# A change to a kernel

A Trainium2 kernel in raw Bass. Each change is traced through the code before it is run; then its result is given, and at the end why.

## The inputs

From the reference program:

~~~python
kernel_name = 'mk_lm_tower_d1_tok_ids1024_r4_9ceb83'
~~~

The reference program's inputs, by name, type and shape:

~~~text
x: int32 [8, 512]
L0_tok_W: float32 [50257, 256]
L0_tok_lora_A: float32 [8, 50257]
L0_tok_lora_B: float32 [256, 8]
L0_attn_W_Q: float32 [16, 256, 1]
L0_attn_W_K: float32 [16, 256, 1]
L0_attn_W_V: float32 [16, 256, 64]
L0_attn_W_O: float32 [256, 64, 16]
L0_ffn_W: float32 [256, 256]
L0_ffn_b: float32 [256]
L0_ffn_lora_down: float32 [4, 100]
L0_ffn_lora_up: float32 [50, 4]
L0_ffn_down_aux: float32 [100, 256]
L0_ffn_up_aux: float32 [256, 50]
~~~

## The kernel

This version passes the check below. Parts that the changes do not touch are left out, as marked.

~~~python
from contextlib import ExitStack
import concourse.bass as bass
from concourse import mybir
F32 = mybir.dt.float32
F32R = mybir.dt.float32r
I32 = mybir.dt.int32
ALU = mybir.AluOpType
ACT = mybir.ActivationFunctionType
P = 128
BATCHES = 8
C = 4
T = C * P
D = 256
KD = D // P
H = 16
E = 64
HE = H * E
PAIRS = HE // P
G = 4
HG = H // G
FEAT = 2
R = 8
COPIES = 4
QKV = HE + 2 * H
THIRD = QKV // 3
VLAST = HE - 2 * THIRD
# ... lines 27 to 33 left out
C_LO_K, C_LO_Q, C_HEAD, C_HALFPI = 3 * P, 3 * P + 1, 3 * P + 2, 3 * P + 2 + HG
C_EPS, C_POWER = C_HALFPI + 1, C_HALFPI + 2
N_CONST = C_POWER + 1
class Batch:
    def __init__(self, fixed, reg=None):
        self.fixed, self.reg = fixed, reg
        self.parity = fixed % 2
    def __add__(self, n):
        return Batch(self.fixed + n, self.reg)
    def times(self, n, k=0):
        v = self.fixed * n + k
        return v if self.reg is None else self.reg * (2 * n) + v
def done(b, per, k):
    return b.times(per, k)
# ... lines 48 to 50 left out
def tower(nc, idx, table, wqkv, wo, wff, ld_t, lu_t, da, ua_t, lb_t, bias, consts, out):
    with ExitStack() as ctx:
# ... lines 53 to 56 left out
        cst = sb("cst", [P, N_CONST])
# ... lines 58 to 62 left out
        wqkv_hi, wqkv_lo = (sb(f"wqkv_{n}", [P, KD, QKV], F32R) for n in ("hi", "lo"))
# ... lines 64 to 70 left out
        h1 = sb("h1", [P, 2, C, D])
        h2 = sb("h2", [P, C, D])
        y1, y2 = sb("y1", [P, C, D]), sb("y2", [P, C, D])
        y1_hi, y1_lo = (sb(f"y1_{n}", [P, KD, T], F32R) for n in ("hi", "lo"))
        y2_hi, y2_lo = (sb(f"y2_{n}", [P, KD, T], F32R) for n in ("hi", "lo"))
        ln = [sb(f"ln{i}", [P, C, 6]) for i in (1, 2)]
        ln_mv = [sb(f"ln_mv{i}", [P, C, 2]) for i in (1, 2)]
        ln_ve = [sb(f"ln_ve{i}", [P, C]) for i in (1, 2)]
        ln_rstd = [sb(f"ln_rstd{i}", [P, C]) for i in (1, 2)]
        V = sb("V", [P, C, HE])
        th = sb("th", [P, C, 2 * H])
# ... lines 82 to 91 left out
        wts = sb("wts", [P, 2, H, P])
        st_mask = sb("st_mask", [P, HG, E])
        st_hi = sb("st_hi", [P, HG * E], F32R)
        st = sb("st", [P, HG * E], F32R)
        at_hi, at_lo = (sb(f"at_{n}", [P, PAIRS, C, P], F32R) for n in ("hi", "lo"))
        outb = sb("outb", [P, 2, C, D])
        raw_qkv = V[:, :, :].rearrange("p c n -> p (c n)")[:, 0:KD * QKV].rearrange("p (k n) -> p k n", k=KD)
        raw = wts[:, :, :, :].rearrange("p a h t -> p (a h t)")
        raw_wo = raw[:, 0:PAIRS * D].rearrange("p (k n) -> p k n", k=PAIRS)
        raw_ff = raw[:, PAIRS * D:(PAIRS + KD) * D].rearrange("p (k n) -> p k n", k=KD)
        small = h2[:, :, :]
        raw_da, raw_ua, raw_lb, low2 = (small[:, i, :] for i in range(4))
# ... lines 104 to 112 stand in the diff
        s_cst, s_idx, s_wqkv, s_wo, s_small = (sem(n) for n in ("cst_loaded", "idx_loaded", "wqkv_loaded", "wo_loaded", "small_loaded"))
        s_zero, s_low, s_whi, s_wdone, s_lb2, s_lbhi = (
            sem(n) for n in ("zeros_ready", "low_rank_mm", "w_hi_ready", "w_ready", "lb2_ready", "lb_hi_ready"))
        s_lowc, s_wff, s_lbs = sem("low_rank_copied"), sem("wff_whole"), sem("lb_stack_ready")
        s_idxc = sem("idx_copied")
        s_gather = [sem(f"gathered{i}") for i in range(2)]
        s_arep, s_atp, s_ahi, s_ast, s_lora, s_h1 = (
            sem(n) for n in ("a_rep_ready", "a_turned", "a_hi_ready", "a_stack_ready", "lora_mm", "h1_ready"))
        s_stats = [sem(f"ln{i}_stats") for i in (1, 2)]
        s_mv = [sem(f"ln{i}_mean_var") for i in (1, 2)]
        s_ve = [sem(f"ln{i}_var_eps") for i in (1, 2)]
        s_rstd = [sem(f"ln{i}_rstd") for i in (1, 2)]
        s_y = [sem(f"y{i}_ready") for i in (1, 2)]
        s_ytp = [sem(f"y{i}_turned") for i in (1, 2)]
        s_yhi = [sem(f"y{i}_hi_ready") for i in (1, 2)]
        s_ylo = [sem(f"y{i}_lo_ready") for i in (1, 2)]
        s_vmm, s_vev, s_fk, s_fq, s_cumk = (
            sem(n) for n in ("qkv_mm", "qkv_copied", "k_features", "q_features", "k_sums_mm"))
        s_krep, s_prod, s_den, s_rden, s_fqn, s_qrep = (
            sem(n) for n in ("k_rep_ready", "den_products", "den_ready", "rden_ready", "fqn_ready", "q_rep_ready"))
        s_ktp, s_khi, s_kmix, s_kgrp = (sem(n) for n in ("k_turned", "k_hi_ready", "k_mix_ready", "k_group_ready"))
        s_qtp, s_qhi, s_qmix, s_qhead, s_qgrp = (
            sem(n) for n in ("q_turned", "q_hi_ready", "q_mix_ready", "q_head_ready", "q_group_ready"))
        s_wmm, s_wts, s_at = sem("weights_mm"), sem("weights_masked"), sem("attention_mm")
        s_stmm, s_stm, s_sthi, s_st = (
            sem(n) for n in ("state_mm", "state_masked", "state_hi_ready", "state_ready"))
        s_athi, s_atlo = sem("at_hi_ready"), sem("at_lo_ready")
        s_omm, s_h2, s_h2b, s_ffmm, s_out = (
# ... lines 141 to 176 left out
        def _(pool):
            def gather(b, fresh=False):
                if not fresh:
                    pool.wait_ge(s_h1, done(b + -2, 2, 2))
                nc.gpsimd.tensor_copy(idx_cur[:, b.parity, :], idx_sb[:, bass.ds(b.times(C), C)]).then_inc(s_idxc, 1)
                pool.wait_ge(s_idxc, done(b, 1, 1))
                nc.gpsimd.tensor_tensor(idx_seen[:, :], idx_cur[:, b.parity, :], idx_cur[:, b.parity, :], ALU.add)
                for c in range(C):
                    pool.indirect_dma_start(
                        out=emb[:, b.parity, c, :], out_offset=None, in_=table,
                        in_offset=bass.IndirectOffsetOnAxis(ap=idx_cur[:, b.parity, c:c + 1], axis=0),
                    ).then_inc(s_gather[b.parity], 16)
            def add_bias(b):
                pool.wait_ge(s_h2, done(b, 2, 2))
                pool.wait_ge(s_stored[b.parity], done_parity(b, 16, 16))
# ... lines 192 to 223 stand in the diff
                return nc.tensor.matmul(*args, skip_group_check=True, **kw)
            def split_mm(dst, lhs, rhs, slabs):
                n = 0
                for k in range(slabs):
                    for x, w in ((0, 0), (1, 0), (0, 1)):
                        last = mm(dst, lhs(x, k), rhs(w, k), start=(n == 0), stop=(n == 3 * slabs - 1))
                        n += 1
                return last
            def low_rank():
                pe.wait_ge(s_small, 16 * SMALL_LOADS)
                mm(misc[0:4, 0:D], raw_ld[0:100, 0:4], raw_da[0:100, :], start=True, stop=True).then_inc(s_low, 1)
                pe.wait_ge(s_lowc, 1)
                mm(misc[0:50, 0:D], raw_lu[0:4, 0:50], low1[0:4, :], start=True, stop=True).then_inc(s_low, 1)
# ... lines 237 to 241 left out
            def turn(src):
                for c in range(C):
                    last = nc.tensor.transpose(misc[:, c * P:(c + 1) * P], src(c), ident)
                return last
            def turn_a(b):
# ... lines 247 to 256 stand in the diff
                last.then_inc(s_lora, 1)
            def turn_y(which, y, b, pair):
                pe.wait_ge(s_y[which], done(b, 2, pair + 1))
                for i in range(2):
                    for k in range(KD):
                        j = k * 2 + i
# ... lines 263 to 287 stand in the diff
                    last.then_inc(s_omm, 1)
            def k_sums(b):
                pe.wait_ge(s_fk, done(b, 1, 1))
                mm(misc[:, 0:C * H * FEAT], causal, fk[:, :, :].rearrange("p c n -> p (c n)"), start=True, stop=False)
                n = H * FEAT
                for c in range(C - 1):
                    later = C - 1 - c
                    last = mm(misc[:, (c + 1) * n:C * n].rearrange("p (c n) -> p c n", n=n), ones,
                              fk[:, c, :].unsqueeze(1).to_broadcast([P, later, n]), start=False, stop=(c == C - 2))
# ... lines 297 to 303 stand in the diff
                turn(lambda c: q_rep[:, c, :]).then_inc(s_qtp, 1)
            def weights(b, c, g):
                n = c * G + g
                if n == 0:
                    pe.wait_ge(s_kgrp, done(b, 1, 1))
                    pe.wait_ge(s_qhead, done(b, 1, 1))
                if n >= 2:
                    pe.wait_ge(s_wts, done(b, C * G, n - 1))
# ... lines 312 to 329 stand in the diff
                    pe.wait_ge(s_stm, done(b, C - 1, c))
                for g in range(G):
                    last = mm(state_ps[32 * g:32 * (g + 1), :], k_rep[:, c, 32 * g:32 * (g + 1)],
                              V[:, c, g * HG * E:(g + 1) * HG * E], start=(c == 0), stop=True,
                              tile_position=(0, 32 * g))
                last.then_inc(s_stmm, 1)
            def attend(b, c, g):
                pe.wait_ge(s_wts, done(b, C * G, c * G + g + 1))
# ... lines 338 to 408 stand in the diff
                    heads_free(b, c, first)
                    if c > 0:
# ... lines 411 to 453 stand in the diff
                                         bias=cst[:, C_HALFPI:C_HALFPI + 1])
                    nc.scalar.activation(pairs[:, :, :, 1], th[:, :, o:o + H], ACT.Sin,
                                         scale=QUARTER_PI).then_inc(ready, 1)
            def hi_of_misc(turned, ready, mixed_before):
                act.wait_ge(*turned)
                if mixed_before is not None:
                    act.wait_ge(*mixed_before)
                copy(round_hi[:, :], misc).then_inc(ready, 1)
            def k_groups(b):
                act.wait_ge(s_kmix, done(b, 1, 1))
# ... lines 464 to 467 left out
            def q_groups(b):
                act.wait_ge(s_qmix, done(b, 1, 1))
# ... lines 470 to 473 left out
            def y_hi(which, hi, b, pair):
                act.wait_ge(s_ytp[which], done(b, 2, pair + 1))
                copy(hi[:, :, 2 * pair * P:2 * (pair + 1) * P], misc.rearrange("p (k t) -> p k t", k=KD))\
                    .then_inc(s_yhi[which], 1)
            def state_hi(b, c):
                act.wait_ge(s_stm, done(b, C - 1, c + 1))
# ... lines 480 to 486 stand in the diff
            copy(wqkv_hi[:, :, :], raw_qkv).then_inc(s_whi, 1)
            act.wait_ge(s_wo, 16)
            copy(wo_hi[:, :, :], raw_wo).then_inc(s_whi, 1)
            act.wait_ge(s_low, 1)
            copy(low1[0:4, :], misc[0:4, 0:D]).then_inc(s_lowc, 1)
            act.wait_ge(s_low, 2)
            copy(low2[0:50, :], misc[0:50, 0:D]).then_inc(s_lowc, 1)
            act.wait_ge(s_lb2, 1)
            copy(round_hi[:, 0:D], lb2).then_inc(s_lbhi, 1)
# ... lines 496 to 526 stand in the diff
            y_hi(1, y2_hi, e, 1)
        @block.vector
        def _(dve):
            tt = nc.vector.tensor_tensor
            def stack(dst, hi, whole, lo_rows):
# ... lines 532 to 539 stand in the diff
            def a_to_stack(b):
                dve.wait_ge(s_ahi, done(b, 1, 1))
                stack(a_stack[:, :], round_hi[:, :], misc, lo_k).then_inc(s_ast, 1)
            def add_lora(b, pair):
# ... lines 544 to 568 stand in the diff
                tt(lo[:, :, t], misc.rearrange("p (k t) -> p k t", k=KD), hi[:, :, t].bitcast(F32),
                   ALU.subtract).then_inc(s_ylo[which], 1)
            def k_copies(b):
                dve.wait_ge(s_fk, done(b, 1, 1))
                nc.vector.tensor_copy(
                    k_rep[:, :, :].rearrange("p c (g n x) -> p (c g) n x", g=G, n=COPIES),
                    fk[:, :, :].rearrange("p c (g x) -> p (c g) x", g=G).unsqueeze(2)
                    .to_broadcast([P, C * G, COPIES, HG * FEAT])).then_inc(s_krep, 1)
            def q_over_den(b):
# ... lines 578 to 580 left out
                tt(flat(prod), flat(fq), misc[:, 0:C * H * FEAT], ALU.mult).then_inc(s_prod, 1)
                dve.wait_ge(s_prod, done(b, 1, 1))
# ... lines 583 to 591 left out
                nc.vector.tensor_copy(
                    q_rep[:, :, :].rearrange("p c (g n x) -> p (c g) n x", g=G, n=COPIES),
                    fqn[:, :, :].rearrange("p c (g x) -> p (c g) x", g=G).unsqueeze(2)
                    .to_broadcast([P, C * G, COPIES, HG * FEAT])).then_inc(s_qrep, 1)
            def k_to_mix(b, first):
                dve.wait_ge(s_khi, done(b, 1, 1))
                if not first:
                    dve.wait_ge(s_kgrp, done(b + -1, 1, 1))
                stack(k_mix[:, :], round_hi[:, :], misc, lo_k).then_inc(s_kmix, 1)
            def q_to_mix(b, first):
                dve.wait_ge(s_qhi, done(b, 1, 1))
                if not first:
                    dve.wait_ge(s_qgrp, done(b + -1, 1, 1))
                stack(q_mix[:, :], round_hi[:, :], misc, lo_q).then_inc(s_qmix, 1)
            def q_heads(b):
                dve.wait_ge(s_qmix, done(b, 1, 1))
                for h in range(HG):
                    last = nc.vector.tensor_scalar(q_head[:, h, :], q_mix[:, :], cst[:, C_HEAD + h:C_HEAD + h + 1],
                                                   None, ALU.mult)
# ... lines 611 to 618 stand in the diff
                n = c * G + g
                dve.wait_ge(s_wmm, done(b, C * G, n + 1))
                if c >= 2:
                    dve.wait_ge(s_at, done(b, C * G, n - 2 * G + 1))
                tt(wts[:, c % 2, g * HG:(g + 1) * HG, :], ps[:, 5 + n % 2, :].rearrange("p (h t) -> p h t", t=P),
                   causal.unsqueeze(1).to_broadcast([P, HG, P]), ALU.mult).then_inc(s_wts, 1)
            def mask_state(b, c):
                dve.wait_ge(s_stmm, done(b, C - 1, c + 1))
                tt(st_mask[:, :, :], state_ps.rearrange("p (h e) -> p h e", e=E),
                   cst[:, C_HEAD:C_HEAD + HG].unsqueeze(2).to_broadcast([P, HG, E]), ALU.mult).then_inc(s_stm, 1)
            def state_to_stack(b, c):
                dve.wait_ge(s_sthi, done(b, C - 1, c + 1))
# ... lines 631 to 637 stand in the diff
                if pair == 0:
                    dve.wait_ge(s_h2b, done(b, 1, 1))
                o = outb[:, b.parity, 2 * pair:2 * pair + 2, :]
                tt(o, o, misc_pair, ALU.add).then_inc(s_out, 1)
            nc.vector.memset(h2[:, :, :], 0.0).then_inc(s_zero, 1)
# ... lines 643 to 645 left out
            b0 = Batch(0)
# ... lines 647 to 650 left out
            tt(raw_ff, raw_ff, misc_pair, ALU.add).then_inc(s_wff, 1)
            dve.wait_ge(s_lbhi, 1)
            stack(lb_stack[:, :], round_hi[:, 0:D], lb2, lo_q).then_inc(s_lbs, 1)
            for n, (lo, whole, hi) in enumerate(((wqkv_lo, raw_qkv, wqkv_hi), (wo_lo, raw_wo, wo_hi),
                                                 (wff_lo, raw_ff, wff_hi))):
                dve.wait_ge(s_whi, n + 1)
                tt(lo[:, :, :], whole, hi[:, :, :].bitcast(F32), ALU.subtract).then_inc(s_wdone, 1)
            a_copies(b0)
# ... lines 659 to 729 stand in the diff
    row = np.arange(P)
    a[:, C_CAUSAL:C_CAUSAL + P] = row[:, None] <= row[None, :]
    a[:, C_ONES:C_ONES + P] = 1
    a[:, C_IDENT:C_IDENT + P] = np.eye(P)
    copy = row // (HG * FEAT) % COPIES
# ... lines 735 to 742 left out
def kernel(x, L0_tok_W, L0_tok_lora_A, L0_tok_lora_B, L0_attn_W_Q, L0_attn_W_K, L0_attn_W_V, L0_attn_W_O,
# ... lines 744 to 763 left out
    arrays, args = {}, []
    for name, a in layout.items():
        a = np.ascontiguousarray(a)
        arrays[f"in_{name}"] = a
        args.append(nc.dram_tensor(f"in_{name}", a.shape, mybir.dt.from_np(a.dtype), kind="ExternalInput").ap())
    args.append(nc.dram_tensor("out_h", (BATCHES * T, D), F32, kind="ExternalOutput").ap())
# ... lines 770 to 772 left out
~~~

## The check

Each version is built for the chip and then run in the instruction-level simulator with its race detector on. The run must end, and the outputs must be finite and agree with the reference within bounds. A version can fail by a data race, a semaphore race, a deadlock, NaN or inf, wrong values, a read of memory that it has not written, or a refusal by the build. The simulator fills memory that was never written with NaN and refuses most reads of bytes that still belong to an earlier tile.

## Change 1, to the kernel above

~~~diff
--- before.py
+++ after.py
@@ -104,9 +104,10 @@
         small_b = y2[:, :, :]
         raw_ld, raw_lu, low1, lb2 = (small_b[:, i, :] for i in range(4))
         ps = ctx.enter_context(nc.psum_tensor("ps", [P, 8, 512], F32))
-        heads_ps = [ps[:, 0:2, :].rearrange("p a (b t) -> p (a b) t", t=P),
-                    ps[:, 3:5, :].rearrange("p a (b t) -> p (a b) t", t=P)]
-        proj_ps = [ps[:, 3 + i, :].rearrange("p (c n) -> p c n", n=D) for i in range(2)]
+        heads_ps = ps[:, 0:2, :].rearrange("p a (b t) -> p (a b) t", t=P)
+        proj_ps = [ps[:, 4 - i, :].rearrange("p (c n) -> p c n", n=D) for i in range(2)]
+        def third_ps(c, j):
+            return ps[:, 3 + (1 + 3 * c + j) % 2, 0:THIRD]
         state_ps = ps[:, 2, 0:HG * E]
         misc = ps[:, 7, :]
         misc_pair = misc.rearrange("p (c n) -> p c n", n=D)
@@ -192,32 +193,40 @@
                 nc.gpsimd.tensor_tensor(outb[:, b.parity, :, :], h2[:, :, :],
                                         bias_sb[:, :].unsqueeze(1).to_broadcast([P, C, D]),
                                         ALU.add).then_inc(s_h2b, 1)
-            def norm_rstd(which, b):
-                pool.wait_ge(s_mv[which], done(b, 1, 1))
-                cols = [cst[:, i:i + 1].to_broadcast([P, C]) for i in (C_EPS, C_POWER)]
-                nc.gpsimd.tensor_tensor(ln_ve[which][:, :], ln_mv[which][:, :, 1], cols[0],
+            def norm_rstd(which, b, pair):
+                pool.wait_ge(s_mv[which], done(b, 2, pair + 1))
+                c = slice(2 * pair, 2 * pair + 2)
+                cols = [cst[:, i:i + 1].to_broadcast([P, 2]) for i in (C_EPS, C_POWER)]
+                nc.gpsimd.tensor_tensor(ln_ve[which][:, c], ln_mv[which][:, c, 1], cols[0],
                                         ALU.add).then_inc(s_ve[which], 1)
-                pool.wait_ge(s_ve[which], done(b, 1, 1))
-                nc.gpsimd.tensor_tensor(ln_rstd[which][:, :], ln_ve[which][:, :], cols[1],
+                pool.wait_ge(s_ve[which], done(b, 2, pair + 1))
+                nc.gpsimd.tensor_tensor(ln_rstd[which][:, c], ln_ve[which][:, c], cols[1],
                                         ALU.pow).then_inc(s_rstd[which], 1)
             pool.wait_ge(s_idx, 16)
             b0 = Batch(0)
             gather(b0, fresh=True)
             pool.wait_ge(s_small, 16 * SMALL_LOADS)
             pool.wait_ge(s_cst, 16)
-            norm_rstd(0, b0)
+            norm_rstd(0, b0, 0)
+            norm_rstd(0, b0, 1)
             def run(b, first, last):
+                prev, nxt = b + -1, b + 1
                 if not last:
-                    gather(b + 1, fresh=first)
-                if not first:
-                    add_bias(b + -1)
-                    norm_rstd(1, b + -1)
+                    gather(nxt, fresh=first)
+                if not first:
+                    add_bias(prev)
                 if not last:
-                    norm_rstd(0, b + 1)
+                    norm_rstd(0, nxt, 0)
+                if not first:
+                    norm_rstd(1, prev, 0)
+                    norm_rstd(1, prev, 1)
+                if not last:
+                    norm_rstd(0, nxt, 1)
             iterations(pool, run)
             e = Batch(BATCHES - 1)
             add_bias(e)
-            norm_rstd(1, e)
+            norm_rstd(1, e, 0)
+            norm_rstd(1, e, 1)
         @block.tensor
         def _(pe):
             def mm(*args, **kw):
@@ -247,10 +256,7 @@
                 pe.wait_ge(s_arep, done(b, 1, 1))
                 turn(lambda c: a_rep[:, c, :]).then_inc(s_atp, 1)
             def lora(b, pair):
-                if pair == 0:
-                    pe.wait_ge(s_ast, done(b, 1, 1))
-                else:
-                    pe.wait_ge(s_h1, done(b, 2, 1))
+                pe.wait_ge(s_ast, done(b, 1, 1))
                 for i in range(2):
                     t = (2 * pair + i) * P
                     last = mm(misc_pair[:, i, :], a_stack[:, t:t + P], lb_stack[:, :], start=(i == 0), stop=True)
@@ -263,25 +269,27 @@
                         last = nc.tensor.transpose(misc[:, j * P:(j + 1) * P], y[:, 2 * pair + i, k * P:(k + 1) * P],
                                                    ident)
                 last.then_inc(s_ytp[which], 1)
-            def qkv(b, first):
-                parts = (y1_hi, y1_lo)
-                w = (wqkv_hi, wqkv_lo)
-                for c in range(C):
-                    if c % 2 == 0:
-                        pe.wait_ge(s_ylo[0], done(b, 2, c // 2 + 1))
-                    for j in range(3):
-                        if c > 0:
-                            pe.wait_ge(s_vev, done(b, 3 * C, 3 * (c - 1) + j + 1))
-                        elif not first and j < 2:
-                            pe.wait_ge(s_atlo, done(b + -1, C, 3))
-                        elif not first:
-                            pe.wait_ge(s_stm, done(b + -1, C - 1, C - 1))
-                        split_mm(ps[:, j, 0:THIRD], lambda x, k: parts[x][:, k, c * P:(c + 1) * P],
-                                 lambda x, k: w[x][:, k, j * THIRD:(j + 1) * THIRD], KD).then_inc(s_vmm, 1)
+            def qkv(b, c, j, fresh=None):
+                parts, w = (y1_hi, y1_lo), (wqkv_hi, wqkv_lo)
+                n = 3 * c + j
+                if n in (0, 6):
+                    pe.wait_ge(s_ylo[0], done(b, 2, c // 2 + 1))
+                if n >= 2:
+                    pe.wait_ge(s_vev, done(b, 3 * C, n - 1))
+                elif b.reg is None and b.fixed == 1:
+                    pe.wait_ge(s_vev, done(b + -1, 3 * C, 3 * C - 1 + n))
+                elif b.reg is not None or b.fixed > 0:
+                    pe.wait_ge(s_h2, done(b + -2, 2, n + 1))
+                split_mm(third_ps(c, j), lambda x, k: parts[x][:, k, c * P:(c + 1) * P],
+                         lambda x, k: w[x][:, k, j * THIRD:(j + 1) * THIRD], KD).then_inc(s_vmm, 1)
             def out_proj(b, c):
                 parts, w = (at_hi, at_lo), (wo_hi, wo_lo)
-                if c == 0:
-                    pe.wait_ge(s_atlo, done(b, C, C))
+                pe.wait_ge(s_atlo, done(b, C, c + 1))
+                if c % 2 == 0:
+                    if b.reg is not None or b.fixed < BATCHES - 1:
+                        pe.wait_ge(s_vev, done(b + 1, 3 * C, 3 * C - 1 + c // 2))
+                    else:
+                        pe.wait_ge(s_h2, done(b + -1, 2, c // 2 + 1))
                 last = split_mm(proj_ps[c // 2][:, c % 2, :], lambda x, k: parts[x][:, k, c, :],
                                 lambda x, k: w[x][:, k, :], PAIRS)
                 if c % 2 == 1:
@@ -297,7 +305,6 @@
                 last.then_inc(s_cumk, 1)
             def turn_k(b):
                 pe.wait_ge(s_krep, done(b, 1, 1))
-                pe.wait_ge(s_prod, done(b, 1, 1))
                 turn(lambda c: k_rep[:, c, :]).then_inc(s_ktp, 1)
             def turn_q(b):
                 pe.wait_ge(s_qrep, done(b, 1, 1))
@@ -312,18 +319,16 @@
                 mm(ps[:, 5 + n % 2, :].rearrange("p (h t) -> p h t", t=P), k_group[:, g, c * P:(c + 1) * P],
                    q_head[:, :, c * P:(c + 1) * P], start=True, stop=True).then_inc(s_wmm, 1)
             def heads_free(b, c, first):
-                if c == 0:
-                    pe.wait_ge(s_vev, done(b, 3 * C, 3 * C))
-                elif c == 1 and not first:
-                    pe.wait_ge(s_h2, done(b + -1, 2, 2))
-                elif c >= 2:
-                    pe.wait_ge(s_atlo, done(b, C, c - 1))
+                if c > 0:
+                    pe.wait_ge(s_atlo, done(b, C, c))
+                elif not first:
+                    pe.wait_ge(s_atlo, done(b + -1, C, C))
             def cross(b, c):
                 pe.wait_ge(s_st, done(b, C - 1, c))
                 if c == 1:
                     pe.wait_ge(s_qgrp, done(b, 1, 1))
                 for i in range(PAIRS):
-                    mm(heads_ps[c % 2][:, i, :], st[:, (i % 2) * P:(i % 2 + 1) * P],
+                    mm(heads_ps[:, i, :], st[:, (i % 2) * P:(i % 2 + 1) * P],
                        q_group[:, i // 2, c * P:(c + 1) * P], start=(i % 4 == 0), stop=False)
             def state(b, c):
                 if c > 0:
@@ -338,71 +343,86 @@
                 for h in range(g * HG, (g + 1) * HG):
                     half = slice(64 * (h % 2), 64 * (h % 2) + 64)
                     opens = c == 0 and h % 8 < 2
-                    last = mm(heads_ps[c % 2][half, h // 2, :], V[:, c, h * E:(h + 1) * E], wts[:, c % 2, h, :],
+                    last = mm(heads_ps[half, h // 2, :], V[:, c, h * E:(h + 1) * E], wts[:, c % 2, h, :],
                               start=opens, stop=(h % 8 >= 6))
                 last.then_inc(s_at, 1)
             def ffn(b, pair):
                 parts, w = (y2_hi, y2_lo), (wff_hi, wff_lo)
-                if pair == 0:
-                    pe.wait_ge(s_ylo[1], done(b, 2, 2))
-                else:
-                    pe.wait_ge(s_out, done(b, 2, 1))
+                pe.wait_ge(s_ylo[1], done(b, 2, pair + 1))
                 for i in range(2):
                     t = (2 * pair + i) * P
                     last = split_mm(misc_pair[:, i, :], lambda x, k: parts[x][:, k, t:t + P],
                                     lambda x, k: w[x][:, k, :], KD)
                 last.then_inc(s_ffmm, 1)
+            misc_read = []
+            def with_misc(step, *args, until):
+                if misc_read:
+                    pe.wait_ge(*misc_read.pop())
+                step(*args)
+                misc_read.append(until)
+            def do_turn_a(b):
+                with_misc(turn_a, b, until=(s_ast, done(b, 1, 1)))
+            def do_lora(b, pair):
+                with_misc(lora, b, pair, until=(s_h1, done(b, 2, pair + 1)))
+            def do_turn_y(which, y, b, pair):
+                with_misc(turn_y, which, y, b, pair, until=(s_ylo[which], done(b, 2, pair + 1)))
+            def do_ffn(b, pair):
+                with_misc(ffn, b, pair, until=(s_out, done(b, 2, pair + 1)))
             pe.wait_ge(s_cst, 16)
             low_rank()
+            misc_read.append((s_wff, 1))
+            b0 = Batch(0)
+            do_turn_a(b0)
+            pe.wait_ge(s_lbs, 1)
+            for pair in range(2):
+                do_lora(b0, pair)
+            for pair in range(2):
+                do_turn_y(0, y1, b0, pair)
             pe.wait_ge(s_wdone, 3)
-            b0 = Batch(0)
-            turn_a(b0)
-            lora(b0, 0)
-            lora(b0, 1)
-            pe.wait_ge(s_h1, done(b0, 2, 2))
-            turn_y(0, y1, b0, 0)
-            pe.wait_ge(s_ylo[0], done(b0, 2, 1))
-            turn_y(0, y1, b0, 1)
-            def slot(b, c, second, first, last):
-                if c == 0 and not last:
-                    if not second:
-                        lora(b + 1, 0)
-                    else:
-                        lora(b + 1, 1)
-                if c == 1 and not first:
-                    if not second:
-                        pe.wait_ge(s_h1, done(b + 1, 2, 2)) if not last else pe.wait_ge(s_qmix, done(b, 1, 1))
-                    else:
-                        pe.wait_ge(s_ylo[1], done(b + -1, 2, 1))
-                    turn_y(1, y2, b + -1, int(second))
-                if c == 2 and not first:
-                    ffn(b + -1, int(second))
-                if c == 3 and not last:
-                    if second:
-                        pe.wait_ge(s_ylo[0], done(b + 1, 2, 1))
-                    elif not first:
-                        pe.wait_ge(s_out, done(b + -1, 2, 2))
-                    else:
-                        pe.wait_ge(s_h1, done(b + 1, 2, 2))
-                    turn_y(0, y1, b + 1, int(second))
+            for c in range(C - 1):
+                for j in range(3):
+                    qkv(b0, c, j)
+            def between(b, c, g, first, last):
+                prev, nxt = b + -1, b + 1
+                if not last:
+                    if (c, g) == (0, 1):
+                        do_lora(nxt, 1)
+                    if (c, g) == (0, 3):
+                        do_turn_y(0, y1, nxt, 0)
+                    if c > 0 and g == 1:
+                        qkv(nxt, c - 1, 0)
+                    if (c, g) == (2, 1):
+                        do_turn_y(0, y1, nxt, 1)
+                    if c > 0 and g == 3:
+                        qkv(nxt, c - 1, 1)
+                        qkv(nxt, c - 1, 2)
+                if not first:
+                    if (c, g) == (1, 3):
+                        do_turn_y(1, y2, prev, 0)
+                    if (c, g) == (2, 3):
+                        do_turn_y(1, y2, prev, 1)
+                    if (c, g) == (3, 1):
+                        do_ffn(prev, 0)
+                    if (c, g) == (3, 3):
+                        do_ffn(prev, 1)
             def run(b, first, last):
-                qkv(b, first)
-                if not first:
-                    out_proj(b + -1, 0)
-                    out_proj(b + -1, 1)
-                pe.wait_ge(s_ylo[0], done(b, 2, 2))
-                k_sums(b)
-                if not first:
-                    out_proj(b + -1, 2)
-                turn_k(b)
-                if not first:
-                    out_proj(b + -1, 3)
-                pe.wait_ge(s_kmix, done(b, 1, 1))
+                prev = b + -1
+                for j in range(3):
+                    qkv(b, C - 1, j)
+                if not first:
+                    out_proj(prev, 0)
+                with_misc(k_sums, b, until=(s_prod, done(b, 1, 1)))
+                if not first:
+                    out_proj(prev, 1)
+                with_misc(turn_k, b, until=(s_kmix, done(b, 1, 1)))
+                if not first:
+                    out_proj(prev, 2)
+                with_misc(turn_q, b, until=(s_qmix, done(b, 1, 1)))
+                if not first:
+                    out_proj(prev, 3)
                 if not last:
-                    turn_a(b + 1)
-                    pe.wait_ge(s_ast, done(b + 1, 1, 1))
-                turn_q(b)
-                pe.wait_ge(s_qmix, done(b, 1, 1))
+                    do_turn_a(b + 1)
+                    do_lora(b + 1, 0)
                 weights(b, 0, 0)
                 weights(b, 0, 1)
                 for c in range(C):
@@ -411,43 +431,36 @@
                         cross(b, c)
                     if c < C - 1:
                         state(b, c)
-                    weights(b, c, 2)
-                    attend(b, c, 0)
-                    weights(b, c, 3)
-                    attend(b, c, 1)
-                    slot(b, c, False, first, last)
-                    if c < C - 1:
-                        weights(b, c + 1, 0)
-                    attend(b, c, 2)
-                    if c < C - 1:
-                        weights(b, c + 1, 1)
-                    attend(b, c, 3)
-                    slot(b, c, True, first, last)
+                    for g in range(G):
+                        if g < 2:
+                            weights(b, c, g + 2)
+                        elif c < C - 1:
+                            weights(b, c + 1, g - 2)
+                        attend(b, c, g)
+                        between(b, c, g, first, last)
+                pe.wait_ge(*misc_read.pop())
             iterations(pe, run)
             e = Batch(BATCHES - 1)
             for c in range(C):
                 out_proj(e, c)
-            turn_y(1, y2, e, 0)
-            pe.wait_ge(s_ylo[1], done(e, 2, 1))
-            turn_y(1, y2, e, 1)
-            ffn(e, 0)
-            ffn(e, 1)
+            for pair in range(2):
+                do_turn_y(1, y2, e, pair)
+            for pair in range(2):
+                do_ffn(e, pair)
         @block.scalar
         def _(act):
             def copy(dst, src):
                 return nc.scalar.activation(dst, src, ACT.Copy)
-            def v_copy(b, c):
-                for j in range(3):
-                    act.wait_ge(s_vmm, done(b, 3 * C, 3 * c + j + 1))
-                    if j < 2:
-                        copy(V[:, c, j * THIRD:(j + 1) * THIRD], ps[:, j, 0:THIRD]).then_inc(s_vev, 1)
-                    else:
-                        copy(V[:, c, 2 * THIRD:HE], ps[:, 2, 0:VLAST])
-                        nc.scalar.activation(th[:, c, :], ps[:, 2, VLAST:THIRD], ACT.Tanh).then_inc(s_vev, 1)
+            def v_copy(b, c, j):
+                act.wait_ge(s_vmm, done(b, 3 * C, 3 * c + j + 1))
+                src = third_ps(c, j)
+                if j < 2:
+                    copy(V[:, c, j * THIRD:(j + 1) * THIRD], src).then_inc(s_vev, 1)
+                else:
+                    copy(V[:, c, 2 * THIRD:HE], src[:, 0:VLAST])
+                    nc.scalar.activation(th[:, c, :], src[:, VLAST:THIRD], ACT.Tanh).then_inc(s_vev, 1)
             def features(b):
                 act.wait_ge(s_vev, done(b, 3 * C, 3 * C))
-                if not (b.reg is None and b.fixed == 0):
-                    act.wait_ge(s_qrep, done(b + -1, 1, 1))
                 for f, ready, o in ((fk, s_fk, H), (fq, s_fq, 0)):
                     pairs = f[:, :, :].rearrange("p c (h f) -> p c h f", f=FEAT)
                     nc.scalar.activation(pairs[:, :, :, 0], th[:, :, o:o + H], ACT.Sin, scale=QUARTER_PI,
@@ -480,7 +493,7 @@
                 copy(st_hi[:, :], st_mask[:, :, :].rearrange("p h e -> p (h e)")).then_inc(s_sthi, 1)
             def heads_hi(b, c):
                 act.wait_ge(s_at, done(b, C * G, (c + 1) * G))
-                copy(at_hi[:, :, c, :], heads_ps[c % 2]).then_inc(s_athi, 1)
+                copy(at_hi[:, :, c, :], heads_ps).then_inc(s_athi, 1)
             act.wait_ge(s_cst, 16)
             nc.scalar.activation(rden[:, 0:1], cst[:, 0:1], ACT.Silu)
             act.wait_ge(s_wqkv, 16)
@@ -496,31 +509,38 @@
             act.wait_ge(s_wff, 1)
             copy(wff_hi[:, :, :], raw_ff).then_inc(s_whi, 1)
             b0 = Batch(0)
-            hi_of_misc((s_atp, 1), s_ahi, (s_wdone, 3))
+            hi_of_misc((s_atp, 1), s_ahi, (s_lbs, 1))
             y_hi(0, y1_hi, b0, 0)
             y_hi(0, y1_hi, b0, 1)
+            for c in range(C - 1):
+                for j in range(3):
+                    v_copy(b0, c, j)
             def run(b, first, last):
-                for c in range(C):
-                    v_copy(b, c)
+                prev, nxt = b + -1, b + 1
+                for j in range(3):
+                    v_copy(b, C - 1, j)
                 features(b)
                 hi_of_misc((s_ktp, done(b, 1, 1)), s_khi, (s_ast, done(b, 1, 1)))
                 k_groups(b)
+                hi_of_misc((s_qtp, done(b, 1, 1)), s_qhi, (s_kmix, done(b, 1, 1)))
                 if not last:
-                    hi_of_misc((s_atp, done(b + 1, 1, 1)), s_ahi, (s_kmix, done(b, 1, 1)))
-                hi_of_misc((s_qtp, done(b, 1, 1)), s_qhi, (s_ast, done(b + 1, 1, 1)) if not last else None)
+                    hi_of_misc((s_atp, done(nxt, 1, 1)), s_ahi, (s_qmix, done(b, 1, 1)))
                 q_groups(b)
                 for c in range(C):
                     if c < C - 1:
                         state_hi(b, c)
-                    if c == 1 and not first:
-                        y_hi(1, y2_hi, b + -1, 0)
-                    if c == 3 and not last:
-                        y_hi(0, y1_hi, b + 1, 0)
+                    if c > 0 and not last:
+                        v_copy(nxt, c - 1, 0)
+                    if c == 2 and not last:
+                        y_hi(0, y1_hi, nxt, 1)
                     heads_hi(b, c)
-                    if c == 1 and not first:
-                        y_hi(1, y2_hi, b + -1, 1)
-                    if c == 3 and not last:
-                        y_hi(0, y1_hi, b + 1, 1)
+                    if c == 0 and not last:
+                        y_hi(0, y1_hi, nxt, 0)
+                    if c > 0 and not last:
+                        v_copy(nxt, c - 1, 1)
+                        v_copy(nxt, c - 1, 2)
+                    if c in (1, 2) and not first:
+                        y_hi(1, y2_hi, prev, c - 1)
             iterations(act, run)
             e = Batch(BATCHES - 1)
             y_hi(1, y2_hi, e, 0)
@@ -532,8 +552,6 @@
                 return nc.vector.scalar_tensor_tensor(dst, hi.bitcast(F32), lo_rows, whole, ALU.mult, ALU.add)
             def a_copies(b):
                 dve.wait_ge(s_gather[b.parity], done_parity(b, 16 * C, 16 * C))
-                if not (b.reg is None and b.fixed == 0):
-                    dve.wait_ge(s_atp, done(b + -1, 1, 1))
                 nc.vector.tensor_copy(
                     a_rep[:, :, 0:COPIES * R].rearrange("p c (n r) -> p c n r", r=R),
                     emb[:, b.parity, :, D:ROW].unsqueeze(2).to_broadcast([P, C, COPIES, R])).then_inc(s_arep, 1)
@@ -544,25 +562,23 @@
                 dve.wait_ge(s_lora, done(b, 2, pair + 1))
                 tt(h1[:, b.parity, 2 * pair:2 * pair + 2, :], emb[:, b.parity, 2 * pair:2 * pair + 2, 0:D],
                    misc_pair, ALU.add).then_inc(s_h1, 1)
-            def norm_stats(which, x, ready, b):
+            def norm_stats(which, x, ready, b, pair):
                 dve.wait_ge(*ready)
-                for c in range(C):
+                tiles = range(2 * pair, 2 * pair + 2)
+                for c in tiles:
                     last = nc.vector.bn_stats(ln[which][:, c, :], x[:, c, :])
                 last.then_inc(s_stats[which], 1)
                 dve.wait_ge(s_cst, 16)
-                dve.wait_ge(s_stats[which], done(b, 1, 1))
-                for c in range(C):
+                dve.wait_ge(s_stats[which], done(b, 2, pair + 1))
+                for c in tiles:
                     last = nc.vector.bn_aggr(ln_mv[which][:, c, :], ln[which][:, c, :])
                 last.then_inc(s_mv[which], 1)
-            def norm_apply(which, x, y, b):
-                dve.wait_ge(s_rstd[which], done(b, 1, 1))
-                if not (b.reg is None and b.fixed == 0):
-                    dve.wait_ge(s_ytp[which], done(b + -1, 2, 2))
-                for c in range(C):
+            def norm_apply(which, x, y, b, pair):
+                dve.wait_ge(s_rstd[which], done(b, 2, pair + 1))
+                for c in range(2 * pair, 2 * pair + 2):
                     last = nc.vector.tensor_scalar(y[:, c, :], x[:, c, :], ln_mv[which][:, c, 0:1],
                                                    ln_rstd[which][:, c:c + 1], ALU.subtract, ALU.mult)
-                    if c % 2 == 1:
-                        last.then_inc(s_y[which], 1)
+                last.then_inc(s_y[which], 1)
             def y_lo(which, hi, lo, b, pair):
                 dve.wait_ge(s_yhi[which], done(b, 2, pair + 1))
                 t = slice(2 * pair * P, 2 * (pair + 1) * P)
@@ -611,8 +627,6 @@
                 last.then_inc(s_qhead, 1)
             def add_attention(b, pair):
                 dve.wait_ge(s_omm, done(b, 2, pair + 1))
-                if pair == 0 and not (b.reg is None and b.fixed == 0):
-                    dve.wait_ge(s_h2b, done(b + -1, 1, 1))
                 tt(h2[:, 2 * pair:2 * pair + 2, :], h1[:, b.parity, 2 * pair:2 * pair + 2, :], proj_ps[pair],
                    ALU.add).then_inc(s_h2, 1)
             def mask(b, c, g):
@@ -631,7 +645,7 @@
                 stack(st[:, :], st_hi[:, :], st_mask[:, :, :].rearrange("p h e -> p (h e)"), lo_k).then_inc(s_st, 1)
             def heads_lo(b, c):
                 dve.wait_ge(s_athi, done(b, C, c + 1))
-                tt(at_lo[:, :, c, :], heads_ps[c % 2], at_hi[:, :, c, :].bitcast(F32), ALU.subtract)\
+                tt(at_lo[:, :, c, :], heads_ps, at_hi[:, :, c, :].bitcast(F32), ALU.subtract)\
                     .then_inc(s_atlo, 1)
             def add_ffn(b, pair):
                 dve.wait_ge(s_ffmm, done(b, 2, pair + 1))
@@ -659,71 +673,84 @@
             a_to_stack(b0)
             add_lora(b0, 0)
             add_lora(b0, 1)
-            norm_stats(0, h1[:, 0, :, :], (s_h1, 2), b0)
-            norm_apply(0, h1[:, 0, :, :], y1, b0)
-            y_lo(0, y1_hi, y1_lo, b0, 0)
-            y_lo(0, y1_hi, y1_lo, b0, 1)
+            for pair in range(2):
+                norm_stats(0, h1[:, 0, :, :], (s_h1, pair + 1), b0, pair)
+            for pair in range(2):
+                norm_apply(0, h1[:, 0, :, :], y1, b0, pair)
+            for pair in range(2):
+                y_lo(0, y1_hi, y1_lo, b0, pair)
+            def between(b, c, g, first, last):
+                prev, nxt = b + -1, b + 1
+                if c > 0 and g == 1:
+                    heads_lo(b, c - 1)
+                if c < C - 1 and g == 1:
+                    mask_state(b, c)
+                if c < C - 1 and g == 2:
+                    state_to_stack(b, c)
+                if not last:
+                    x = h1[:, nxt.parity, :, :]
+                    if (c, g) == (0, 1):
+                        norm_stats(0, x, (s_h1, done(nxt, 2, 1)), nxt, 0)
+                    if (c, g) == (0, 3):
+                        add_lora(nxt, 1)
+                        norm_apply(0, x, y1, nxt, 0)
+                    if (c, g) == (1, 1):
+                        y_lo(0, y1_hi, y1_lo, nxt, 0)
+                    if (c, g) == (1, 3):
+                        norm_stats(0, x, (s_h1, done(nxt, 2, 2)), nxt, 1)
+                    if (c, g) == (2, 1):
+                        norm_apply(0, x, y1, nxt, 1)
+                    if (c, g) == (2, 2):
+                        y_lo(0, y1_hi, y1_lo, nxt, 1)
+                if not first:
+                    if (c, g) == (0, 3):
+                        norm_stats(1, h2, (s_h2, done(prev, 2, 1)), prev, 0)
+                    if (c, g) == (1, 2):
+                        norm_stats(1, h2, (s_h2, done(prev, 2, 2)), prev, 1)
+                    if (c, g) == (1, 3):
+                        norm_apply(1, h2, y2, prev, 0)
+                    if (c, g) == (2, 0):
+                        y_lo(1, y2_hi, y2_lo, prev, 0)
+                    if (c, g) == (2, 3):
+                        norm_apply(1, h2, y2, prev, 1)
+                    if (c, g) == (3, 1):
+                        y_lo(1, y2_hi, y2_lo, prev, 1)
+                    if (c, g) == (3, 3):
+                        add_ffn(prev, 0)
             def run(b, first, last):
                 prev, nxt = b + -1, b + 1
+                k_copies(b)
+                q_over_den(b)
+                if not first:
+                    add_attention(prev, 0)
+                k_to_mix(b, first)
+                q_to_mix(b, first)
+                q_heads(b)
+                if not first:
+                    add_attention(prev, 1)
                 if not last:
                     a_copies(nxt)
-                if not first:
-                    add_attention(prev, 0)
-                k_copies(b)
-                q_over_den(b)
-                k_to_mix(b, first)
-                if not last:
                     a_to_stack(nxt)
-                if not first:
-                    add_attention(prev, 1)
-                q_to_mix(b, first)
-                q_heads(b)
+                    add_lora(nxt, 0)
                 for c in range(C):
-                    mask(b, c, 0)
-                    mask(b, c, 1)
-                    if c < C - 1:
-                        mask_state(b, c)
-                    if c > 0:
-                        heads_lo(b, c - 1)
-                    if c == 0 and not first:
-                        norm_stats(1, h2, (s_h2, done(prev, 2, 2)), prev)
-                    if c == 1 and not last:
-                        add_lora(nxt, 1)
-                    if c == 2 and not first:
-                        y_lo(1, y2_hi, y2_lo, prev, 1)
-                    if c == 3 and not first:
-                        add_ffn(prev, 1)
-                    mask(b, c, 2)
-                    if c < C - 1:
-                        state_to_stack(b, c)
-                    mask(b, c, 3)
-                    if c == 0 and not last:
-                        add_lora(nxt, 0)
-                    if c == 0 and not first:
-                        norm_apply(1, h2, y2, prev)
-                    if c == 1 and not first:
-                        y_lo(1, y2_hi, y2_lo, prev, 0)
-                    if c == 1 and not last:
-                        norm_stats(0, h1[:, nxt.parity, :, :], (s_h1, done(nxt, 2, 2)), nxt)
-                    if c == 2 and not first:
-                        add_ffn(prev, 0)
-                    if c == 2 and not last:
-                        norm_apply(0, h1[:, nxt.parity, :, :], y1, nxt)
-                    if c == 3 and not last:
-                        y_lo(0, y1_hi, y1_lo, nxt, 0)
+                    for g in range(G):
+                        mask(b, c, g)
+                        between(b, c, g, first, last)
                 heads_lo(b, C - 1)
-                if not last:
-                    y_lo(0, y1_hi, y1_lo, nxt, 1)
+                if not first:
+                    add_ffn(prev, 1)
             iterations(dve, run)
             e = Batch(BATCHES - 1)
-            add_attention(e, 0)
-            add_attention(e, 1)
-            norm_stats(1, h2, (s_h2, done(e, 2, 2)), e)
-            norm_apply(1, h2, y2, e)
-            y_lo(1, y2_hi, y2_lo, e, 0)
-            y_lo(1, y2_hi, y2_lo, e, 1)
-            add_ffn(e, 0)
-            add_ffn(e, 1)
+            for pair in range(2):
+                add_attention(e, pair)
+            for pair in range(2):
+                norm_stats(1, h2, (s_h2, done(e, 2, pair + 1)), e, pair)
+            for pair in range(2):
+                norm_apply(1, h2, y2, e, pair)
+            for pair in range(2):
+                y_lo(1, y2_hi, y2_lo, e, pair)
+            for pair in range(2):
+                add_ffn(e, pair)
 def constants():
     import numpy as np
     a = np.zeros((P, N_CONST), np.float32)
~~~

### Trace

1. Hunks in order.
   - PSUM views: `heads_ps` is now one view of banks 0-1. `proj_ps` pair 0 is bank 4 and pair 1 is bank 3. `third_ps(c, j)` puts third n=3c+j in bank 4 (n even) or bank 3 (n odd).
   - Pool: `norm_rstd` works per pair, and its order within `run` changes.
   - PE: `lora`, `qkv`, `out_proj`, `turn_k`, `heads_free`, `cross`, `attend` and `ffn` get new waits. `with_misc` guards bank 7. `between` replaces `slot`, and qkv of the next batch moves into the current run.
   - ACT: `v_copy` works per third, `features` loses its s_qrep wait, `hi_of_misc` is reordered.
   - DVE: the norm steps work per pair, waits are dropped in `a_copies`, `norm_apply` and `add_attention`, and `run` is reordered.

2. Banks 3 and 4 inside one batch. For n>=2, `pe.wait_ge(s_vev, done(b, 3 * C, n - 1))` means thirds 0..n-2 are copied out, and n-2 is the last user of the same bank. For j=2 the increment sits on the Tanh, the second ACT read of that bank, and ACT is a strict FIFO. This closes.

3. Banks 3 and 4 between batches.
   - Batch 1, n=0 waits s_vev 11 (third 10, bank 4); n=1 waits 12 (third 11, bank 3).
   - Batch 4, n=0: run 3 earlier did `out_proj` of batch 2, so bank 4 held pair 0 of batch 2. The wait is s_h2 `done(b + -2, 2, 1)`, which is `add_attention(2, 0)`. n=1 waits for pair 1, bank 3.
   - `out_proj(prev, 0)` waits s_vev 11 of the current batch (bank 4) and c=2 waits 12 (bank 3).
   - For batch 7 `out_proj` waits s_h2 of batch 6; batch 7's thirds were already waited for by `out_proj(6)`.
   The swap in `proj_ps` is exactly what makes these parities match.

4. Could `Batch` with a register take the wrong branch? `b.reg is None and b.fixed == 1` is meant for true batch 1. The body of `iterations` is left out. With `first` peeled at batch 0, nxt is `Batch(1)` and takes that branch; inside a register loop nxt is at least 2, and s_h2 of nxt-2 exists. Nothing printed contradicts this.

5. Banks 0-1, now single. `heads_free` for c>0 waits s_atlo(b,c), the DVE read of heads c-1, which itself waits for the ACT read through s_athi. For c=0 it waits s_atlo(b-1,4). It stands before `cross` and `attend`. Opening flags: at c=0, h=0,1 and 8,9 start, covering both 64-partition halves of both banks; at c>0, i=0 and 4 start. The Trainium skill's PSUM page says a starting matmul clears bits over its bank and written quadrants, so the other columns overwrite and then accumulate. Bank 2 now holds only state; `state(b,0)` follows s_st(b-1,3), waited for in `cross(b-1,3)`.

6. Bank 7. Each `with_misc` pops the last-reader wait. Run order: k_sums (s_prod), turn_k (s_kmix), turn_q (s_qmix), turn_a (s_ast), lora 0 and 1 (s_h1), y1 pair 0, y2 pair 0, y1 pair 1, y2 pair 1 (s_ylo), ffn 0 and 1 (s_out). Every `until` is the DVE read that follows the ACT read. Does the list cross a traced loop boundary? `pe.wait_ge(*misc_read.pop())` empties it at each run's end. In run 0 the final entry is s_ylo[0] of batch 1, value 2 counted from the batch. The entry left by the prologue is popped by run 0's k_sums.

7. `round_hi`: the first `hi_of_misc` waits s_lbs, the `lb_stack` read; then k waits s_ast, q waits s_kmix, a waits s_qmix. Each is the previous reader.

8. Removed waits.
   - `a_copies`: DVE earlier ran `a_to_stack` of the previous batch, which waited s_ahi, itself after s_atp.
   - `norm_apply`: y1 and y2 were turned before `y_lo`, which waited s_yhi after s_ytp; both pairs precede the next batch's apply.
   - `add_attention`: `add_ffn(prev-1, 0)` already waited s_h2b.
   - `features`: ACT waited s_at of the previous batch, which needed PE's s_qhead wait, and that chain runs through s_qmix, s_qtp and s_qrep; k readers come through s_kmix.

9. Overwrites by early qkv.
   - `v_copy(nxt, c-1, 0)` writes V[:, c-1] after `heads_hi(b, c-1)` waited all of that chunk's attends. `state(b, c-1)` also precedes those on PE, and matmuls complete in program order by the TensorE page.
   - `th` rows are written after ACT waited s_qtp of b, which follows s_qrep and so DVE's s_fq wait on `features(b)`.
   - `y1_hi` pair 0 of nxt is written after ACT waited s_vmm for all thirds of b; `y1_lo` follows s_yhi.
   - V aliases `raw_qkv`, but PE waits s_wdone 3 before the first qkv.
   - `y2_hi` is rewritten after s_ytp[1], which PE issues after the previous run's ffn.

10. Deadlock, run head. PE: thirds 9-11, out_proj 0, k_sums, out_proj 1, turn_k, out_proj 2, turn_q, out_proj 3, turn_a, lora 0. DVE: k copies, q over den, attention 0 (needs out_proj 1), k mix, q mix, q heads, attention 1 (needs out_proj 3), a copies, a stack, lora add. ACT: features, k hi, k groups, q hi, a hi, q groups. Each wait points to something already issued; `a_hi` wants s_qmix, which DVE gives before it needs s_omm 2.

11. Deadlock, chunk 0, then 1. DVE (0,3) adds lora 1, issued by PE at (0,1), then applies nxt pair 0, whose rstd Pool computes right after add_bias. PE (0,3) turns it. PE c=1 waits s_atlo 1: DVE reaches `heads_lo(b,0)` after masks (1,0) and (1,1), whose weights were issued at (0,2) and (0,3). Only then does DVE wait on `mask_state(b,1)`, which needs PE past `heads_free`. `y_lo` nxt 0 at (1,1) releases qkv(nxt,0,0); ACT's `v_copy(nxt,0,0)` before `heads_hi(b,1)` is satisfied by PE (1,1).

12. Chunks 2 and 3. DVE (2,0) needs y2 pair 0 hi: PE turned it at (1,3), and ACT reaches it after thirds 1 and 2. `norm_apply(0,nxt,1)` at (2,1) precedes PE's turn; ACT `y_hi` comes after third 3, issued by PE just before that turn. y_lo at (2,2) precedes mask (2,3), which PE needs only at (2,3). PE (3,1) ffn 0 waits s_ylo[1] 2, given at DVE (3,1). PE (3,3) ffn 1 waits s_out 1, given after mask (3,3). The final s_out 2 needs `heads_lo(b,3)`, fed by attend(3,3). No cycle.

13. Pool order is nxt 0, prev 0, prev 1, nxt 1; DVE stats come at (0,1), (0,3), (1,2), (1,3), the same order. All s_stats, s_mv, s_ve and s_rstd waits use 2 per batch, in prologue and tail too. `[P, 2]` operands are SBUF only, legal for Pool.

14. First and last run. Run 0 skips prev, run 7 skips nxt; in run 7 y2 pair 0 waits s_qmix. The tail applies, turns and adds by pair, with s_out 1 before ffn 1.

15. Weighing: no fault found. The riskiest new access is qkv of the next batch into banks 3 and 4, shared with the projection; it is closed by the s_h2 wait on batch b-2 and the s_vev 11 and 12 waits in `out_proj`. What remains is the unseen `iterations`. The forecast is a pass.

Verdict before the run: it passes the check (chance of passing: 89 in 100).

### Result

The version passed the check.

## Why change 1 passed

A near version deadlocked:

~~~text
DeadlockException: Deadlock detected!
simulate(): machine quiescent with 27 timeline(s) still parked — deadlock:
  core 0 I-152: parked on SemWait { wait: SyncWait { sync_type: semaphore, id: 125, ant_name: Some("ln1_mean_var"), wait_mode: sem_ge_imm, wait_value: Some(4), wait_reg: None }, receive_overhead_ns: 35 }
  core 0 I-2294: parked on SemWait { wait: SyncWait { sync_type: semaphore, id: 163, ant_name: Some("state_masked"), wait_mode: sem_ge_imm, wait_value: Some(2), wait_reg: None }, receive_overhead_ns: 8 }
[cut]
~~~

From that version to this one (the hunks that bear on the fault; 6 others are left out):

~~~diff
--- before.py
+++ after.py
@@ -688,8 +682,8 @@
             def between(b, c, g, first, last):
                 prev, nxt = b + -1, b + 1
+                if c > 0 and g == 1:
+                    heads_lo(b, c - 1)
                 if c < C - 1 and g == 1:
                     mask_state(b, c)
-                if c > 0 and g == 1:
-                    heads_lo(b, c - 1)
                 if c < C - 1 and g == 2:
                     state_to_stack(b, c)
~~~

The easiest place to break is chunk 1 of the vector queue. On the tensor queue `heads_free` stands before `state`, and with one `heads_ps` view it waits `s_atlo` at 1 before chunk 1. That count comes from `heads_lo(b, 0)`. `mask_state(b, 1)` in turn waits `s_stmm` at 2, which `state(b, 1)` gives. Both vector steps fall at (1, 1), and `heads_lo(b, c - 1)` is printed first, so the chain runs forward.

In the near version `mask_state` came first. The vector queue then waited for `state(0, 1)`, while the tensor queue waited in `heads_free` for the `heads_lo(0, 0)` queued behind that wait: a cycle in run 0.

The message fits. "state_masked" at 2 is likely the ACT wait in `state_hi(0, 1)`, since the tensor queue stops before its own wait for that value in `state(0, 2)`. "ln1_mean_var" at 4 is likely Pool's `norm_rstd(0, nxt, 1)` for batch 1, whose statistics come at (1, 3), beyond the stop. The lines naming the tensor and vector waits are cut. The deciding rule comes from the code: each queue meets its waits in program order, so a wait must not precede the work that releases it.

On a chip. No chip run of this version is shown, and a pass in the simulator leaves that open.

The trace in hindsight. The forecast was right. Step 11 decided it: it puts `heads_lo(b,0)` before the wait in `mask_state(b,1)`, "which needs PE past `heads_free`", the exact cycle of the near version. Step 6 is false at "Every `until` is the DVE read that follows the ACT read". The `until` values `s_prod`, `s_h1` and `s_out` mark DVE reads of `misc` with no ACT read before them; only `s_kmix`, `s_qmix`, `s_ast` and `s_ylo` follow one. Its conclusion survives, since each is still the last reader. Step 1 is false where it lists `cross` and `attend` among the steps that "get new waits": in the diff only their `heads_ps` view changes, and `turn_k` only loses its own `s_prod` wait, which `with_misc` now makes. Step 4 rested on the left-out body of `iterations`; the pass settles that doubt for the simulator.

To carry over. When two alternating PSUM buffers become one, the wait for the buffer moves a chunk closer; check that the vector queue issues the step freeing it before any wait on tensor work queued behind that wait.
